# A change to a kernel

A Trainium2 kernel in raw Bass for eight cores. Each change is traced through the code before it is run; then its result is given, and at the end why.

## The inputs

From the reference program:

~~~python
kernel_name = 'mk_seq_preln_d1_jaxref_2048_f1e665'
def setup_inputs(seed: int = 0):
    np.random.seed(seed)
    _w = jnp.asarray
    def _L0_attn_setup():
        import math
        import jax, jax.numpy as jnp
        import numpy as np
        B, S, D, H, DH = (2, 2048, 2048, 16, 128)
        def _alibi_slopes(n):
            def pow2(m):
                start = 2 ** (-2 ** (-(math.log2(m) - 3)))
                return [start * start ** i for i in range(m)]
            if math.log2(n).is_integer():
                return pow2(n)
            c = 2 ** math.floor(math.log2(n))
            return pow2(c) + _alibi_slopes(2 * c)[0::2][:n - c]
        def _alibi_mask(n_heads, q_len, kv_len):
            slopes = jnp.asarray(np.array(_alibi_slopes(n_heads), dtype=np.float32))
            bias = slopes[:, None, None] * jnp.arange(kv_len, dtype=jnp.float32)[None, None, :]
            i = jnp.arange(q_len)[:, None]
            j = jnp.arange(kv_len)[None, :]
            causal = jnp.where(j > i, -jnp.inf, 0.0).astype(jnp.float32)
            return causal[None, :, :] + bias
        key = jax.random.key(seed)
        k1, k2, k3, k4, k5 = jax.random.split(key, 5)
        scale = 1.0 / math.sqrt(D)
        return {'resid_pre': jax.random.normal(k1, (B, S, D), dtype=jnp.float32), 'Wq': jax.random.normal(k2, (H * DH, D), dtype=jnp.float32) * scale, 'Wk': jax.random.normal(k3, (H * DH, D), dtype=jnp.float32) * scale, 'Wv': jax.random.normal(k4, (H * DH, D), dtype=jnp.float32) * scale, 'Wo': jax.random.normal(k5, (D, H * DH), dtype=jnp.float32) * scale}
    _L0_attn_in = _L0_attn_setup()
    def _L0_ffn_setup():
        import jax, jax.numpy as jnp
        import numpy as np
        ZERO_POINT = 128.0
        def _dequant(wq, scale):
            return (wq.astype(jnp.float32) - ZERO_POINT) * scale[:, None]
        key = jax.random.key(seed)
        ks = jax.random.split(key, 7)
        H, I = (2048, 8192)
        B, S = (2, 2048)
        hidden_state = jax.random.normal(ks[0], (B, S, H), dtype=jnp.float32)
        gate_w = jax.random.randint(ks[1], (I, H), 0, 256, dtype=jnp.int32)
        up_w = jax.random.randint(ks[2], (I, H), 0, 256, dtype=jnp.int32)
        down_w = jax.random.randint(ks[3], (H, I), 0, 256, dtype=jnp.int32)
        gate_scale = jax.random.uniform(ks[4], (I,), dtype=jnp.float32) * 0.02
        up_scale = jax.random.uniform(ks[5], (I,), dtype=jnp.float32) * 0.02
        down_scale = jax.random.uniform(ks[6], (H,), dtype=jnp.float32) * 0.02
        return {'hidden_state': hidden_state, 'gate_w': gate_w, 'gate_scale': gate_scale, 'up_w': up_w, 'up_scale': up_scale, 'down_w': down_w, 'down_scale': down_scale}
    _L0_ffn_in = _L0_ffn_setup()
    _d = {
        "L0_attn_resid_pre": _L0_attn_in["resid_pre"],
        "L0_attn_Wq": _L0_attn_in["Wq"],
        "L0_attn_Wk": _L0_attn_in["Wk"],
        "L0_attn_Wv": _L0_attn_in["Wv"],
        "L0_attn_Wo": _L0_attn_in["Wo"],
        "L0_ffn_gate_w": _L0_ffn_in["gate_w"],
        "L0_ffn_gate_scale": _L0_ffn_in["gate_scale"],
        "L0_ffn_up_w": _L0_ffn_in["up_w"],
        "L0_ffn_up_scale": _L0_ffn_in["up_scale"],
        "L0_ffn_down_w": _L0_ffn_in["down_w"],
        "L0_ffn_down_scale": _L0_ffn_in["down_scale"],
    }
    _x0 = _d["L0_attn_resid_pre"]
    _d["L0_attn_resid_pre"] = jax.random.normal(jax.random.fold_in(jax.random.key(seed), 1), (16, 2048, 2048), dtype=_x0.dtype)
    del _x0
    return _d
~~~

## The kernel

This version passes the check below. Parts that the changes do not touch are left out, as marked.

~~~python
import math
from contextlib import ExitStack
import numpy as np
import ml_dtypes
import concourse.bass as bass
import concourse.mybir as mybir
from concourse.bass_utils import run_bass_kernel_spmd
F32 = mybir.dt.float32
BF16 = mybir.dt.bfloat16
I32 = mybir.dt.int32
AX = mybir.AxisListType.X
ALU = mybir.AluOpType
AF = mybir.ActivationFunctionType
B, S, D, H, DH = 16, 2048, 2048, 16, 128
NC = 8
I = 8192
BL = B // NC
T = BL * S
DC = D // 128
ICN = I // 128
TT = T // 128
TB = T // 512
NQ = S // 128
NG = NQ // 4
TBS = S // 512
DB = D // 512
EPS = 1e-5
ISQ = 1.0 / math.sqrt(DH)
NEG = -1.0e30
CLIP = 1024.0
NHD = BL * H
NR = NHD * NQ
NU = 3 * TBS
QN = NU * 4
LNROW = NQ // 8
MAX_LAG = 1
EXP_LAG = 2
SCALE_LAG = 3
TURN_LAG = 4
V_LAG = 4
AV_LAG = 8
END_LAG = AV_LAG + 1
CH = tuple((qt + 4) // 4 for qt in range(NQ))
CH_UP = tuple(sum(CH[:qt]) for qt in range(NQ + 1))
GR = tuple((qt + 8) // 8 for qt in range(NQ))
GR_UP = tuple(sum(GR[:qt]) for qt in range(NQ + 1))
def chunks(row):
    return (row // NQ) * CH_UP[NQ] + CH_UP[row % NQ]
def groups(row):
    return (row // NQ) * GR_UP[NQ] + GR_UP[row % NQ]
def _room(qt):
    def width(lag):
        return ((qt - lag) % NQ + 1) * 128
    act = (CH[qt] * 0.18 + width(0) * 0.00083 + 0.48 + width(EXP_LAG) * 0.00084
           + GR[(qt - TURN_LAG) % NQ] * 0.17 + width(TURN_LAG) * 0.00083 + 0.3)
    dve = (CH[qt] * 0.15 + 0.1 + width(0) * 0.00106
           + 0.14 + width(MAX_LAG) * 0.00105
           + 0.35 + width(SCALE_LAG) * 0.00027 + 0.2)
    pe = 0.1 + width(0) * 0.00043 + width(TURN_LAG) * 0.00065
    if (qt - AV_LAG) % 4 == 0:
        pe += 0.21 * (((qt - AV_LAG) % NQ) + 4)
    return max(0.2, 1.1 * max(act, dve) - pe)
def _fill_table(first):
    room = [_room(qt) for qt in range(NQ)]
    total = sum(room[first:])
    table, done = [], 0.0
    for qt in range(NQ):
        steps = []
        for c in range(CH[qt]):
            if qt >= first:
                done += room[qt] / CH[qt]
            steps.append(min(QN, round(QN * done / total)))
        table.append(steps)
    table[NQ - 1][-1] = QN
    return table
FILL = _fill_table(0)
FILL_LATE = _fill_table(NQ // 2 - 2)
def filled(nh, qt, c):
    if nh == NHD - 1:
        return 0
    if qt < 0:
        return 0
    return (FILL_LATE if nh % H == H - 1 else FILL)[qt][c]
def units_in(row):
    if row < 0 or row >= NR:
        return range(0)
    nh, qt = row // NQ, row % NQ
    return range(filled(nh, qt - 1, -1) // 4, filled(nh, qt, -1) // 4)
def v_units_in(row):
    return [u for u in units_in(row) if u < TBS]
def left(n):
    nh, u = n // NU, n % NU
    if nh == 0:
        return 2 * TBS, TBS
    if u < TBS:
        return 0, nh * TBS + u + 1
    return nh * 2 * TBS + u - TBS + 1, 0
def av_group(row):
    g = row - AV_LAG
    return g // 4 if g >= 0 and g % 4 == 0 and g // 4 < NHD * NG else None
NWB = 6
PRO_EV = 2 * NQ + TBS
def pro_tile(tt, half):
    return 2 * tt + half + max(0, tt // 4 - 1)
def pro_v(tb):
    return 2 * min(4 * tb + 8, NQ) + tb
def turns(step):
    row = step - TURN_LAG
    out = [("p", g) for g in range(GR[row % NQ])] if 0 <= row < NR else []
    out += [("v", tb) for tb in v_units_in(step - V_LAG)]
    if BL > 1 and step < H * NQ:
        out += [("n", half) for half in range(2)
                if step % NQ == LNROW + 3 + half]
    return out
def in_first(turn):
    return turn == ("p", 0) or turn[0] == "n"
STEPS = NR + END_LAG
TURNS = [turns(step) for step in range(STEPS)]
TURN_UP = [PRO_EV + sum(len(t) for t in TURNS[:step]) for step in range(STEPS + 1)]
FIRST_UP = [PRO_EV + sum(in_first(k) for t in TURNS[:step] for k in t)
            for step in range(STEPS + 1)]
SECOND_UP = [sum(not in_first(k) for t in TURNS[:step] for k in t)
             for step in range(STEPS + 1)]
V_TURN = {(0, tb): pro_v(tb) + 1 for tb in range(TBS)}
N_TURN, N_FIRST = {}, {}
for _step in range(STEPS):
    for _k, (_kind, _n) in enumerate(TURNS[_step]):
        if _kind == "v":
            V_TURN[((_step - V_LAG) // NQ + 1, _n)] = TURN_UP[_step] + _k + 1
        if _kind == "n":
            N_TURN[_step // NQ] = TURN_UP[_step] + _k + 1
            N_FIRST[_step // NQ] = FIRST_UP[_step + 1]
def _alibi_slopes(n):
    def pow2(m):
        start = 2 ** (-(2 ** (-(math.log2(m) - 3))))
        return [start * start ** i for i in range(m)]
    if math.log2(n).is_integer():
        return pow2(n)
    c = 2 ** math.floor(math.log2(n))
    return pow2(c) + _alibi_slopes(2 * c)[0::2][: n - c]
def build_program():
    nc = bass.Bass("TRN2", target_bir_lowering=False)
    def dram(name, shape, dt, kind):
        return nc.dram_tensor(name, shape, dt, kind=kind).ap()
# ... lines 145 to 165 left out
    HW = D // 2
    JOBS = 6 * ICN
    JOBS_HEAD = -(-JOBS // NHD)
    def cast_job(ji):
        if ji < 4 * ICN:
            src, dst = ((wgi, wgbf), (wui, wubf))[(ji // 2) % 2]
            return src[ji // 4], dst[ji // 4], (ji % 2) * HW
        k = ji - 4 * ICN
        return wdi[k // 2], wdbf[k // 2], (k % 2) * HW
    with ExitStack() as ctx:
        def sem(name):
            return ctx.enter_context(nc.semaphore(name))
        def sems(name, n):
            return [sem(f"{name}{i}") for i in range(n)]
# ... lines 180 to 203 left out
        s_exp = sem("s_exp")
        s_rec = sem("s_rec")
        s_psc = sem("s_psc")
        s_tp = sem("s_tp")
        s_tpev = sem("s_tpev")
# ... lines 209 to 238 left out
        def sb(name, shape, dt, stack=ctx):
            return stack.enter_context(nc.sbuf_tensor(name, shape, dt))
# ... lines 241 to 254 left out
        with ExitStack() as pa:
# ... lines 256 to 260 left out
            SX = [sb(f"SX{i}", [128, max(S, D)], F32, pa) for i in range(3)]
            PP = [sb(f"PP{i}", [128, max(S, D)], BF16, pa) for i in range(3)]
            PT = sb("PT", [128, NQ, 512], BF16, pa)
# ... lines 264 to 269 left out
            pr_ps = [pa.enter_context(nc.psum_tensor(f"prps{i}", [128, 512], F32))
                     for i in range(2)]
            sc_ps = [pa.enter_context(nc.psum_tensor(f"scps{i}", [128, 512], F32))
                     for i in range(3)]
            tp_ps = [pa.enter_context(nc.psum_tensor(f"tpps{i}", [128, 8, 128], BF16))
                     for i in range(2)]
            z_ps = pa.enter_context(nc.psum_tensor("zps", [128, 512], F32))
        with ExitStack() as pbc:
# ... lines 278 to 280 left out
            with ExitStack() as pb:
# ... lines 282 to 286 left out
                o_ps = [pb.enter_context(nc.psum_tensor(f"ops{i}", [128, 512], F32))
                        for i in range(6)]
                tp2_ps = [pb.enter_context(
                    nc.psum_tensor(f"tp2ps{i}", [128, 8, 128], BF16))
                    for i in range(2)]
            with ExitStack() as pc:
# ... lines 293 to 297 left out
                ps8 = [pc.enter_context(nc.psum_tensor(f"ps8_{i}", [128, 512], F32))
                       for i in range(8)]
        def sv(j, n=1):
            return st[:, j:j + n]
        XB = SX + [xt]
        HC = DC // 2
        HS = S // 2
        LNS = 40
        def wait_attention(e):
            e.wait_ge(s_z, NHD * NG)
            e.wait_ge(s_zev, NHD * NG)
            e.wait_ge(s_tpev, FIRST_UP[STEPS])
            e.wait_ge(s_tpev1, SECOND_UP[STEPS])
            e.wait_ge(s_psc, NR)
            e.wait_ge(s_cast, JOBS)
            for i in range(2):
                e.wait_ge(s_zst[i], NHD * NG // 2 * 16)
                e.wait_ge(s_castst[i], JOBS // 2 * 16)
        def wait_norm2(e):
            e.wait_ge(s_o, TT * DB)
            e.wait_ge(s_norm2, TT)
            e.wait_ge(s_tpev2, 2 * TT)
            for i in range(3):
                e.wait_ge(s_x1st[i], len(range(i, TT, 3)) * 16)
            for i in range(2):
                e.wait_ge(s_xnst[i], TT // 2 * 16)
        with nc.Block() as block:
            @block.sync
            def _(e):
                def x_load(tt):
                    if tt >= 4:
                        e.wait_ge(s_norm, tt - 3)
                    e.dma_start(out=XB[tt % 4][:, :D],
                                in_=x[tt * 128:(tt + 1) * 128, :]
                                ).then_inc(s_xld[tt % 4], 16)
# ... lines 333 to 338 left out
                def blo_load(nh):
                    if nh >= 2:
                        e.wait_ge(s_x, chunks((nh - 1) * NQ))
                    e.dma_start(out=blo[nh % 2][:], in_=biasbi[nh % H][:, :HS]
                                ).then_inc(s_bias[nh % 2], 16)
                def bhi_load(nh):
                    if nh >= 1:
                        e.wait_ge(s_x, chunks(nh * NQ))
                    e.dma_start(out=bhi[:], in_=biasbi[nh % H][:, HS:]
                                ).then_inc(s_bhi, 16)
                def diag_load(nh, i):
                    if nh >= 1:
                        e.wait_ge(s_x, chunks((nh - 1) * NQ + (i + 1) * NQ // 2))
                    e.dma_start(out=diag[i][:],
                                in_=diagi[nh % H][:, i * HS:(i + 1) * HS]
                                ).then_inc(s_diag[i], 16)
                def z_load(zb):
                    if zb >= 2:
                        e.wait_ge(s_o, (zb - 1) * 4 * DB)
                    e.dma_start(out=z_sb[zb % 2][:],
                                in_=zs[:, :, zb * 512:(zb + 1) * 512]
                                .rearrange("h p t -> p h t")
                                ).then_inc(s_zld[zb % 2], 16)
                def xr_load(tt):
                    if tt >= 2:
                        e.wait_ge(s_oev, (tt - 1) * DB)
                    e.dma_start(out=xr[tt % 2][:],
                                in_=x[tt * 128:(tt + 1) * 128, :]
                                ).then_inc(s_xr[tt % 2], 16)
# ... lines 368 to 371 left out
                for row in range(STEPS + 1):
                    nh, qt = row // NQ, row % NQ
                    if row < NR and qt == 0:
                        if nh + 1 < NHD:
                            blo_load(nh + 1)
                        if nh >= 1:
                            bhi_load(nh)
                            diag_load(nh, 1)
                    if row < NR and qt == NQ // 2 and nh + 1 < NHD:
                        diag_load(nh + 1, 0)
                    if BL > 1 and nh < H and qt == 0:
                        tt = NQ + nh
                        e.wait_ge(s_norm, tt)
                        e.dma_start(out=xt[:], in_=x[tt * 128:(tt + 1) * 128, :]
                                    ).then_inc(s_xlds, 16)
                    if BL > 1 and nh < H and qt == LNROW + 5:
                        e.wait_ge(s_tpev, N_FIRST[nh])
                        e.dma_start(
                            out=xn1t[nh // 4][:, :, (nh % 4) * 128:
                                              (nh % 4 + 1) * 128],
                            in_=nst[:]).then_inc(s_nst, 16)
                    if BL > 1 and row == (H - 1) * NQ:
                        e.wait_ge(s_nst, (H - 1) * 16)
                        e.wait_ge(s_proj, H * NU)
                        for tb in range(TBS - 1):
                            e.dma_start(out=xnT[:, :, tb * 512:(tb + 1) * 512],
                                        in_=xn1t[tb]).then_inc(s_xn1[tb], 16)
                    if BL > 1 and row == (H - 1) * NQ + LNROW + 6:
                        e.wait_ge(s_nst, H * 16)
                        e.dma_start(out=xnT[:, :, (TBS - 1) * 512:S],
                                    in_=xn1t[TBS - 1]
                                    ).then_inc(s_xn1[TBS - 1], 16)
                    if row == min(H + 1, NHD - 1) * NQ:
                        if BL > 1:
                            e.wait_ge(s_nst, H * 16)
# ... lines 407 to 409 left out
                    g = av_group(row - 1)
                    if g is not None:
                        s, h, gq = g // (H * NG), (g // NG) % H, g % NG
                        e.wait_ge(s_zev, g + 1)
# ... lines 414 to 420 left out
                for tt in range(TT + 2):
                    if tt < TT:
# ... lines 423 to 426 left out
                        if tt + 2 < TT:
                            xr_load(tt + 2)
                        if tt % 4 == 3 and tt // 4 + 2 < TB:
                            z_load(tt // 4 + 2)
                    if tt >= 2:
# ... lines 432 to 444 left out
                def xn_load(tb):
                    if tb >= 2:
                        e.wait_ge(s_umm, (tb - 1) * ICN)
                    e.dma_start(out=xn2_sb[tb % 2][:], in_=xn2t[tb]
                                ).then_inc(s_xn[tb % 2], 16)
                def x1_load(n):
                    tb, dq, tc = n // (4 * DB), (n // 4) % DB, n % 4
                    if n >= 4:
                        e.wait_ge(s_res, n - 3)
                    e.dma_start(out=x1t[n % 4][:],
                                in_=x1s[(tb * 4 + tc) * 128:
                                        (tb * 4 + tc + 1) * 128,
                                        dq * 512:(dq + 1) * 512]
                                ).then_inc(s_x1r[n % 4], 16)
# ... lines 459 to 477 left out
            def _(e):
                def unit_bank(nh, n):
                    if nh == 0:
                        return (pr_ps + sc_ps)[n % 5]
                    return pr_ps[n % 2]
                def project(nh, u, lo, hi):
# ... lines 484 to 489 left out
                    if lo == 0:
                        e.wait_ge(s_w[w % 3], (w // 3 + 1) * 16)
                        if nh == 0:
                            if j < 2 and tb >= 2:
                                e.wait_ge(s_qkev, 2 * (tb - 2) + j + 1)
                            if j == 2 and tb >= 1:
                                e.wait_ge(s_vtev, tb)
                        if nh >= 1:
# ... lines 498 to 500 left out
                            if qk:
                                e.wait_ge(s_qkev, qk)
                        if nh >= H and nh % H == 0:
                            e.wait_ge(s_xn1[tb], 16)
                    for dc in range(lo, hi):
# ... lines 506 to 511 left out
                def fill(nh, q0, q1):
                    for q in range(q0, q1):
                        project(nh, q // 4, (q % 4) * DC // 4,
                                (q % 4 + 1) * DC // 4)
                def norm_transpose(bank, src, half):
                    for k in range(HC):
                        dc = half * HC + k
                        tp = e.transpose(out=bank[:, k, :],
                                         in_=src[:, dc * 128:(dc + 1) * 128],
                                         identity=id_bf[:])
                    tp.then_inc(s_tp, 1)
                def v_transpose(bank, nh, tb):
                    e.wait_ge(s_vtev, nh * TBS + tb + 1)
                    for k in range(4):
                        tp = e.transpose(
                            out=bank[:, k, :],
                            in_=vT[(nh * TBS + tb) % 4][:, k * 128:(k + 1) * 128],
                            identity=id_bf[:])
                    tp.then_inc(s_tp, 1)
                def p_transpose(row, g):
                    if g == 0:
                        e.wait_ge(s_tpev, FIRST_UP[row + TURN_LAG])
                    else:
                        e.wait_ge(s_tpev1, SECOND_UP[row + TURN_LAG])
                    e.wait_ge(s_psc, row + 1)
                    for k in range(min(8, row % NQ + 1 - g * 8)):
                        kc = g * 8 + k
                        tp = e.transpose(
                            out=tp_ps[g][:, k, :],
                            in_=PP[row % 3][:, kc * 128:(kc + 1) * 128],
                            identity=id_bf[:])
                    tp.then_inc(s_tp, 1)
                def other_transposes(step):
                    groups_now = sum(kind == "p" for kind, _ in TURNS[step])
                    first = FIRST_UP[step] + (groups_now >= 1)
                    second = SECOND_UP[step] + (groups_now == 2)
                    for kind, k in TURNS[step]:
                        if kind == "v":
                            e.wait_ge(s_tpev1, second)
                            v_transpose(tp_ps[1], (step - V_LAG) // NQ + 1, k)
                            second += 1
                        elif kind == "n":
                            e.wait_ge(s_tpev, first)
                            e.wait_ge(s_norm, NQ + step // NQ + 1)
                            norm_transpose(tp_ps[0], xnb, k)
                            first += 1
                def scores(row, c):
                    nh, qt = row // NQ, row % NQ
                    n = chunks(row) + c
                    w = min(512, (qt + 1) * 128 - c * 512)
                    if n >= 3:
                        e.wait_ge(s_x, n - 2)
                    e.matmul(out=sc_ps[n % 3][:, :w],
                             lhsT=qT[nh % 2][:, qt * 128:(qt + 1) * 128],
                             rhs=kT[nh % 2][:, c * 512:c * 512 + w],
                             start=True, stop=True).then_inc(s_sc, 1)
# ... lines 568 to 583 left out
                def pro_fill(tb, q0, q1):
                    e.wait_ge(s_tpev, pro_tile(4 * tb + 3, 1) + 1)
                    for q in range(q0, q1):
                        project(0, 3 * tb + q // 4, (q % 4) * DC // 4,
                                (q % 4 + 1) * DC // 4)
                e.wait_ge(s_const, 4 * 16)
                for tt in range(NQ):
                    e.wait_ge(s_norm, tt + 1)
                    for half in range(2):
                        n = pro_tile(tt, half)
                        if n >= 2:
                            e.wait_ge(s_tpev, n - 1)
                        norm_transpose(tp_ps[n % 2], PP[tt % 3], half)
                    if tt % 4 == 3 and tt >= 7:
                        n = pro_v(tt // 4 - 1)
                        e.wait_ge(s_tpev, n - 1)
# ... lines 600 to 605 left out
                for row in range(STEPS):
                    nh, qt = row // NQ, row % NQ
                    turn = row - TURN_LAG
                    groups_now = GR[turn % NQ] if 0 <= turn < NR else 0
                    if row < NR and qt % 4 == 0:
                        e.wait_ge(s_qkev, 2 * TBS if nh == 0 else
                                  nh * 2 * TBS + TBS + qt // 4 + 1)
                    for c in range(CH[qt] if row < NR else 1):
                        if row < NR:
                            scores(row, c)
                            before = filled(nh, qt, c - 1) if c else \
                                filled(nh, qt - 1, -1)
                            fill(nh + 1, before, filled(nh, qt, c))
                        if c == 0 and av_group(row) is not None:
                            values(av_group(row))
                        if c < groups_now:
                            p_transpose(turn, c)
                    if groups_now == 2 and (row >= NR or CH[qt] == 1):
                        p_transpose(turn, 1)
                    other_transposes(row)
                e.wait_ge(s_x, chunks(NR))
                e.wait_ge(s_tpev, FIRST_UP[STEPS])
                e.wait_ge(s_tpev1, SECOND_UP[STEPS])
                e.wait_ge(s_zev, NHD * NG)
                e.wait_ge(s_wo, 16)
                def norm2_transpose(tt):
                    e.wait_ge(s_norm2, tt + 1)
                    for half in range(2):
                        if tt >= 1:
                            e.wait_ge(s_tpev2, 2 * tt - 1 + half)
                        for k in range(HC):
                            dc = half * HC + k
                            tp = e.transpose(
                                out=tp2_ps[half][:, k, :],
                                in_=xnb2[tt % 2][:, dc * 128:(dc + 1) * 128],
                                identity=id_bf[:])
                        tp.then_inc(s_tp2, 1)
# ... lines 643 to 661 left out
                for tb in range(TB):
# ... lines 663 to 692 left out
                    for dq in range(DB):
# ... lines 694 to 699 left out
                        for ic in range(ICN):
                            nd = p * (ICN // DB) + ic // DB
                            if ic % DB == 0:
                                e.wait_ge(s_wd[nd % NWB],
                                          (nd // NWB + 1) * 16)
                            if dq == 0 and ic == ICN - 4:
                                e.wait_ge(s_h, (tb + 1) * ICN)
                            for tc in range(4):
# ... lines 708 to 716 left out
            def _(e):
                def ln_stats(tt, src):
                    a = LNS + (tt % 3) * 28
                    for j in range(DB):
                        e.bn_stats(out=sv(a + 6 * j, 6),
                                   in_=src[:, j * 512:(j + 1) * 512]
                                   ).then_inc(s_bn, 1)
                    e.wait_ge(s_bn, (tt + 1) * DB)
                    e.bn_aggr(out=sv(a + 24, 2), in_=sv(a, 6 * DB)
                              ).then_inc(s_stat, 1)
                def ln_apply(tt, src, dst):
                    a = LNS + (tt % 3) * 28
                    e.wait_ge(s_rstd, tt + 1)
                    e.tensor_scalar(out=dst[:, :D], in0=src[:, :D],
                                    scalar1=sv(a + 24), scalar2=sv(a + 27),
                                    op0=ALU.subtract, op1=ALU.mult
                                    ).then_inc(s_norm, 1)
                def v_copy(nh, tb, unit):
                    m = nh * TBS + tb
                    e.wait_ge(s_proj, unit + 1)
                    if m >= 4:
                        e.wait_ge(s_tp, V_TURN[((m - 4) // TBS, (m - 4) % TBS)])
                    bank = (pr_ps + sc_ps)[unit % 5] if nh == 0 else pr_ps[unit % 2]
                    e.tensor_copy(out=vT[m % 4][:], in_=bank[:]
                                  ).then_inc(s_vtev, 1)
                def pro_stats(tt):
                    e.wait_ge(s_xld[tt % 4], (tt // 4 + 1) * 16)
                    ln_stats(tt, XB[tt % 4])
                pro_stats(0)
                pro_stats(1)
                for tt in range(NQ):
                    if tt + 2 < NQ:
                        pro_stats(tt + 2)
                    if tt >= 3:
                        e.wait_ge(s_tp, pro_tile(tt - 3, 1) + 1)
                    ln_apply(tt, XB[tt % 4], PP[tt % 3])
                    if tt % 4 == 2 and tt >= 6:
                        v_copy(0, tt // 4 - 1, 3 * (tt // 4 - 1))
                v_copy(0, TBS - 1, 3 * (TBS - 1))
                def biased(row, c):
                    nh, qt = row // NQ, row % NQ
                    n = chunks(row) + c
                    w = min(512, (qt + 1) * 128 - c * 512)
                    e.wait_ge(s_relu, n + 1)
                    if c == 0:
                        if row >= 3:
                            e.wait_ge(s_exp, row - 2)
                        if qt == 0:
                            e.wait_ge(s_bias[nh % 2], (nh // 2 + 1) * 16)
                        if qt == NQ // 2:
                            e.wait_ge(s_bhi, (nh + 1) * 16)
                        if qt % (NQ // 2) == 0:
                            e.wait_ge(s_diag[qt // (NQ // 2)], (nh + 1) * 16)
                    plain = w if c + 1 < CH[qt] else w - 128
                    at = c * 512
                    if plain:
                        half = blo[nh % 2] if at < HS else bhi
                        op = e.scalar_tensor_tensor(
                            out=SX[row % 3][:, at:at + plain],
                            in0=sc_ps[n % 3][:, :plain], scalar=2.0 * CLIP,
                            in1=half[:, at % HS:at % HS + plain],
                            op0=ALU.min, op1=ALU.add)
                    if plain < w:
                        da = (qt % (NQ // 2)) * 128
                        op = e.scalar_tensor_tensor(
                            out=SX[row % 3][:, qt * 128:(qt + 1) * 128],
                            in0=sc_ps[n % 3][:, plain:w], scalar=2.0 * CLIP,
                            in1=diag[qt // (NQ // 2)][:, da:da + 128],
                            op0=ALU.min, op1=ALU.add)
                    op.then_inc(s_x, 1)
                def row_max(row):
                    e.wait_ge(s_x, chunks(row + 1))
                    if row >= 4:
                        e.wait_ge(s_exp, row - 3)
                    e.tensor_reduce(out=sv((row % 4) * 4),
                                    in_=SX[row % 3][:, :(row % NQ + 1) * 128],
                                    axis=AX, op=ALU.max, negate=True
                                    ).then_inc(s_max, 1)
                def p_scale(row):
                    a = (row % 4) * 4
                    w = (row % NQ + 1) * 128
                    e.wait_ge(s_exp, row + 1)
                    e.reciprocal(out=sv(a + 2), in_=sv(a + 1)
                                 ).then_inc(s_rec, 1)
                    e.wait_ge(s_rec, row + 1)
                    e.tensor_scalar(out=PP[row % 3][:, :w],
                                    in0=PP[row % 3][:, :w],
                                    scalar1=sv(a + 2), scalar2=None,
                                    op0=ALU.mult).then_inc(s_psc, 1)
                def p_place2(row):
                    qt = row % NQ
                    w = qt - 7
                    j = qt % 4
                    e.wait_ge(s_tp, TURN_UP[row + TURN_LAG] + 2)
                    if row // 4 >= 1:
                        e.wait_ge(s_z, row // 4)
                    e.tensor_copy(out=PT[:, 8:8 + w, j * 128:(j + 1) * 128],
                                  in_=tp_ps[1][:, :w, :]).then_inc(s_tpev1, 1)
                def v_place(n, nh, tb):
                    e.wait_ge(s_tp, n)
                    if nh >= 2:
                        e.wait_ge(s_z, (nh - 1) * NG)
                    e.tensor_copy(out=vv[nh % 2][:, tb * 4:(tb + 1) * 4, :],
                                  in_=tp_ps[1][:, :4, :]).then_inc(s_tpev1, 1)
                def z_copy(g):
                    e.wait_ge(s_z, g + 1)
                    if g >= 2:
                        e.wait_ge(s_zst[g % 2], (g // 2) * 16)
                    e.tensor_copy(out=zst[g % 2][:], in_=z_ps[:]
                                  ).then_inc(s_zev, 1)
                for row in range(STEPS):
                    nh, qt = row // NQ, row % NQ
                    for tb in v_units_in(row - 1):
                        vh = (row - 1) // NQ + 1
                        v_copy(vh, tb, vh * NU + tb)
                    if row < NR:
                        biased(row, 0)
                    if 0 <= row - MAX_LAG < NR:
                        row_max(row - MAX_LAG)
                    if row < NR and CH[qt] >= 2:
                        biased(row, 1)
                    if 0 <= row - SCALE_LAG < NR:
                        p_scale(row - SCALE_LAG)
                    turn = row - TURN_LAG
                    if 0 <= turn < NR and GR[turn % NQ] == 2:
                        p_place2(turn)
                    if row < NR:
                        for c in range(2, CH[qt]):
                            biased(row, c)
                    if av_group(row) is not None:
                        z_copy(av_group(row))
                    for k, (kind, m) in enumerate(TURNS[row]):
                        if kind == "v":
                            v_place(TURN_UP[row] + k + 1, (row - V_LAG) // NQ + 1, m)
                    if BL > 1 and nh < H and qt == LNROW:
                        e.wait_ge(s_xlds, (nh + 1) * 16)
                        ln_stats(NQ + nh, xt)
                    if BL > 1 and nh < H and qt == LNROW + 2:
                        if nh >= 1:
                            e.wait_ge(s_tp, N_TURN[nh - 1])
                        ln_apply(NQ + nh, xt, xnb)
                wait_attention(e)
                def norm2_apply(tt):
                    a = LNS + (tt % 2) * 28
                    e.wait_ge(s_rstd2, tt + 1)
                    if tt >= 2:
                        e.wait_ge(s_tp2, 2 * (tt - 1))
                    e.tensor_scalar(out=xnb2[tt % 2][:], in0=x1[tt % 3][:],
                                    scalar1=sv(a + 24), scalar2=sv(a + 27),
                                    op0=ALU.subtract, op1=ALU.mult
                                    ).then_inc(s_norm2, 1)
                for tt in range(TT):
                    a = LNS + (tt % 2) * 28
                    e.wait_ge(s_xr[tt % 2], (tt // 2 + 1) * 16)
                    if tt >= 3:
                        e.wait_ge(s_x1st[tt % 3], (tt // 3) * 16)
                    for db in range(DB):
                        n = tt * DB + db
                        e.wait_ge(s_o, n + 1)
                        e.tensor_tensor(out=x1[tt % 3][:, db * 512:(db + 1) * 512],
                                        in0=o_ps[n % 6][:],
                                        in1=xr[tt % 2][:, db * 512:(db + 1) * 512],
                                        op=ALU.add).then_inc(s_oev, 1)
                    for db in range(DB):
                        e.wait_ge(s_oev, tt * DB + db + 1)
                        e.bn_stats(out=sv(a + 6 * db, 6),
                                   in_=x1[tt % 3][:, db * 512:(db + 1) * 512]
                                   ).then_inc(s_bn2, 1)
                    e.wait_ge(s_bn2, (tt + 1) * DB)
                    if tt >= 2:
                        e.wait_ge(s_norm2, tt - 1)
                    e.bn_aggr(out=sv(a + 24, 2), in_=sv(a, 6 * DB)
                              ).then_inc(s_stat2, 1)
                    if tt >= 1:
                        norm2_apply(tt - 1)
                norm2_apply(TT - 1)
                for tb in range(TB):
                    for ic in range(ICN):
# ... lines 895 to 897 left out
                        e.scalar_tensor_tensor(
# ... lines 899 to 901 left out
                            in1=h_sb[:, ic * 512:(ic + 1) * 512],
                            op0=ALU.mult, op1=ALU.mult).then_inc(s_h, 1)
                    if tb == 0:
                        wait_norm2(e)
                        e.wait_ge(s_const, 5 * 16)
                    for dq in range(DB):
                        p = tb * DB + dq
                        e.wait_ge(s_dmm, (p + 1) * ICN)
                        for tc in range(4):
# ... lines 911 to 913 left out
                            e.tensor_tensor(
                                out=ost[n % 4][:],
                                in0=ps8[(dq % 2) * 4 + tc][:],
                                in1=dscb_sb[:, dq * 512:(dq + 1) * 512],
                                op=ALU.mult).then_inc(s_dev, 1)
                        for tc in range(4):
                            n = p * 4 + tc
# ... lines 921 to 926 left out
            def _(e):
                def ln_rstd(tt):
                    a = LNS + (tt % 3) * 28
                    e.wait_ge(s_stat, tt + 1)
                    if tt >= 3:
                        e.wait_ge(s_norm, tt - 2)
                    e.activation(out=sv(a + 26), in_=sv(a + 25), func=AF.Ln,
                                 bias=cv[:, 0:1], scale=1.0).then_inc(s_ln, 1)
                    e.wait_ge(s_ln, tt + 1)
                    e.activation(out=sv(a + 27), in_=sv(a + 26), func=AF.Exp,
                                 bias=0.0, scale=-0.5).then_inc(s_rstd, 1)
                def qk_copy(nh, j, tb, unit):
                    e.wait_ge(s_proj, unit + 1)
                    dst = (qT, kT)[j][nh % 2]
                    bank = (pr_ps + sc_ps)[unit % 5] if nh == 0 else pr_ps[unit % 2]
                    e.activation(out=dst[:, tb * 512:(tb + 1) * 512],
                                 in_=bank[:], func=AF.Copy,
                                 scale=(ISQ, 1.0)[j]).then_inc(s_qkev, 1)
                def p_place(row):
                    qt = row % NQ
                    w = min(8, qt + 1)
                    j = qt % 4
                    e.wait_ge(s_tp, TURN_UP[row + TURN_LAG] + 1)
                    if row // 4 >= 1:
                        e.wait_ge(s_z, row // 4)
                    e.activation(out=PT[:, :w, j * 128:(j + 1) * 128],
                                 in_=tp_ps[0][:, :w, :], func=AF.Copy
                                 ).then_inc(s_tpev, 1)
                def pro_v_place(tb):
                    n = pro_v(tb)
                    e.wait_ge(s_tp, n + 1)
                    e.activation(out=vv[0][:, tb * 4:(tb + 1) * 4, :],
                                 in_=tp_ps[n % 2][:, :4, :], func=AF.Copy
                                 ).then_inc(s_tpev, 1)
                def n_place(n, nh, half):
                    e.wait_ge(s_tp, n)
                    if nh >= 1:
                        e.wait_ge(s_nst, nh * 16)
                    e.activation(out=nst[:, half * HC:(half + 1) * HC, :],
                                 in_=tp_ps[0][:, :HC, :], func=AF.Copy
                                 ).then_inc(s_tpev, 1)
                def relu(row, c):
                    n = chunks(row) + c
                    w = min(512, (row % NQ + 1) * 128 - c * 512)
                    e.wait_ge(s_sc, n + 1)
                    e.activation(out=sc_ps[n % 3][:, :w], in_=sc_ps[n % 3][:, :w],
                                 func=AF.Relu, bias=CLIP, scale=1.0
                                 ).then_inc(s_relu, 1)
                def exps(row):
                    a = (row % 4) * 4
                    w = (row % NQ + 1) * 128
                    e.wait_ge(s_max, row + 1)
                    if row >= 3:
                        e.wait_ge(s_tp, TURN_UP[row - 3 + TURN_LAG]
                                  + GR[(row - 3) % NQ])
                    if row >= 4:
                        e.wait_ge(s_rec, row - 3)
                    e.activation(out=PP[row % 3][:, :w], in_=SX[row % 3][:, :w],
                                 func=AF.Exp, bias=sv(a), scale=1.0,
                                 accum_out=sv(a + 1)).then_inc(s_exp, 1)
                e.wait_ge(s_const, 4 * 16)
                ln_rstd(0)
                ln_rstd(1)
                for tt in range(NQ):
                    if tt + 2 < NQ:
                        ln_rstd(tt + 2)
                    for half in range(2):
                        n = pro_tile(tt, half)
                        e.wait_ge(s_tp, n + 1)
                        e.activation(
                            out=xnT[:, half * HC:(half + 1) * HC,
                                    tt * 128:(tt + 1) * 128],
                            in_=tp_ps[n % 2][:, :HC, :], func=AF.Copy
                        ).then_inc(s_tpev, 1)
                    tb = tt // 4 - 1
                    if tt % 4 == 3 and tt >= 7:
                        pro_v_place(tb)
                        qk_copy(0, 0, tb, 3 * tb + 1)
                    if tt % 4 == 0 and tt >= 8:
                        qk_copy(0, 1, tb - 1, 3 * (tb - 1) + 2)
                qk_copy(0, 1, TBS - 2, 3 * (TBS - 2) + 2)
                for j in range(2):
                    qk_copy(0, j, TBS - 1, 3 * (TBS - 1) + j + 1)
                pro_v_place(TBS - 1)
                for row in range(STEPS):
                    nh, qt = row // NQ, row % NQ
                    turn = row - TURN_LAG
                    for u in units_in(row - 1):
                        if u >= TBS:
                            ph = (row - 1) // NQ + 1
                            qk_copy(ph, u // TBS - 1, u % TBS, ph * NU + u)
                    if row < NR:
                        relu(row, 0)
                    if 0 <= row - EXP_LAG < NR:
                        exps(row - EXP_LAG)
                    if 0 <= turn < NR:
                        p_place(turn)
                    if row < NR:
                        for c in range(1, CH[qt]):
                            relu(row, c)
                    for k, (kind, half) in enumerate(TURNS[row]):
                        if kind == "n":
                            n_place(TURN_UP[row] + k + 1, nh, half)
                    if BL > 1 and nh < H and qt == LNROW + 1:
                        ln_rstd(NQ + nh)
                wait_attention(e)
                def norm2_place(tt):
                    for half in range(2):
                        e.wait_ge(s_tp2, 2 * tt + half + 1)
                        if tt >= 2:
                            e.wait_ge(s_xnst[tt % 2], (tt // 2) * 16)
                        e.activation(out=xs2[tt % 2][:, half * HC:(half + 1) * HC, :],
                                     in_=tp2_ps[half][:, :HC, :], func=AF.Copy
                                     ).then_inc(s_tpev2, 1)
                for tt in range(TT):
                    a = LNS + (tt % 2) * 28
                    e.wait_ge(s_stat2, tt + 1)
                    e.activation(out=sv(a + 26), in_=sv(a + 25), func=AF.Ln,
                                 bias=cv[:, 0:1], scale=1.0).then_inc(s_ln2, 1)
                    e.wait_ge(s_ln2, tt + 1)
                    e.activation(out=sv(a + 27), in_=sv(a + 26), func=AF.Exp,
                                 bias=0.0, scale=-0.5).then_inc(s_rstd2, 1)
                    if tt >= 2:
                        norm2_place(tt - 2)
                def wd_load(nd):
                    if nd >= NWB:
                        e.wait_ge(s_dmm, (nd - NWB + 1) * DB)
                    e.dma_start(out=wd_sb[nd % NWB][:], in_=wdbf[nd % ICN]
                                ).then_inc(s_wd[nd % NWB], 16)
                NWD = TB * ICN
                e.wait_ge(s_o, TT * DB)
                for tb in range(TB):
# ... lines 1059 to 1068 left out
                            norm2_place(TT - 2)
                            norm2_place(TT - 1)
                        if n == 4:
                            wait_norm2(e)
                            for nd in range(NWB):
                                wd_load(nd)
                    for nd in range(tb * ICN + NWB,
                                    min((tb + 1) * ICN + NWB, NWD)):
                        wd_load(nd)
            @block.gpsimd
            def _(e):
                def cast_load(ji):
                    src, dst, at = cast_job(ji)
                    if ji >= 2:
                        e.wait_ge(s_cast, ji - 1)
                    e.dma_start(out=cstg[ji % 2][:], in_=src[:, at:at + HW]
                                ).then_inc(s_castld[ji % 2], 16)
                def cast(ji):
                    src, dst, at = cast_job(ji)
                    e.wait_ge(s_castld[ji % 2], (ji // 2 + 1) * 16)
                    if ji >= 2:
                        e.wait_ge(s_castst[ji % 2], (ji // 2) * 16)
                    e.tensor_scalar(out=cbf[ji % 2][:], in0=cstg[ji % 2][:],
                                    scalar1=-128.0, scalar2=1.0, op0=ALU.add,
                                    op1=ALU.mult).then_inc(s_cast, 1)
                    if ji + 2 < JOBS:
                        cast_load(ji + 2)
                    e.wait_ge(s_cast, ji + 1)
                    e.dma_start(out=dst[:, at:at + HW], in_=cbf[ji % 2][:]
                                ).then_inc(s_castst[ji % 2], 16)
                def w_load(w):
                    if w >= 3:
                        ph, pj = (w - 3) // 3, w % 3
                        e.wait_ge(s_proj, ph * NU + (NU if ph == 0
                                                     else (pj + 1) * TBS))
                    e.dma_start(out=wr[w % 3][:], in_=wqkv[w % (3 * H)]
                                ).then_inc(s_w[w % 3], 16)
                e.wait_ge(s_xld[1], 16)
                for w in range(3):
                    w_load(w)
                e.wait_ge(s_xld[3], (NQ // 4) * 16)
                cast_load(0)
                cast_load(1)
                w_next = 3
                ji = 0
                for nh in range(NHD):
                    for part in range(3):
                        while w_next < min(3 * NHD, 3 * nh + 6 + part):
                            w_load(w_next)
                            w_next += 1
                        stop = min(JOBS, nh * JOBS_HEAD
                                   + (part + 1) * JOBS_HEAD // 3)
                        while ji < stop:
                            cast(ji)
                            ji += 1
                e.wait_ge(s_proj, NHD * NU)
                e.dma_start(out=wo_sb, in_=woh).then_inc(s_wo, 16)
                wait_attention(e)
                for n in range(TB * ICN):
                    ic = n % ICN
                    if n >= 3:
                        e.wait_ge(s_gmm, n - 2)
                        e.wait_ge(s_umm, n - 2)
                    e.dma_start(out=wg_sb[n % 3][:], in_=wgbf[ic]
                                ).then_inc(s_gu[n % 3], 16)
                    e.dma_start(out=wu_sb[n % 3][:], in_=wubf[ic]
                                ).then_inc(s_gu[n % 3], 16)
    return nc
def _prep_inputs(inputs):
    f = lambda name: np.asarray(inputs[name], dtype=np.float32)
    x = f("L0_attn_resid_pre")
    def heads(w):
        return w.reshape(H, 128, DC, 128).transpose(0, 3, 2, 1).reshape(H, 128, D)
    wqkv = np.stack([heads(f("L0_attn_Wv")), heads(f("L0_attn_Wq")),
                     heads(f("L0_attn_Wk"))], axis=1).reshape(3 * H, 128, D)
    woh = f("L0_attn_Wo").reshape(D, H, 128).transpose(2, 1, 0).reshape(128, H * D)
    def chunks_of(w):
        return np.ascontiguousarray(
            np.asarray(w).reshape(ICN, 128, DC, 128).transpose(0, 3, 2, 1)
        ).reshape(ICN, 128, D)
    wdi = np.ascontiguousarray(
        np.asarray(inputs["L0_ffn_down_w"]).reshape(DB, 512, ICN // DB, DB, 128)
        .transpose(0, 2, 4, 3, 1)).reshape(ICN, 128, D)
    base = {
        "wqkv": np.ascontiguousarray(wqkv),
        "woh": np.ascontiguousarray(woh),
        "wgi": chunks_of(inputs["L0_ffn_gate_w"]),
        "wui": chunks_of(inputs["L0_ffn_up_w"]),
        "wdi": wdi,
        "gsc": np.ascontiguousarray(f("L0_ffn_gate_scale").reshape(ICN, 128).T),
        "usc": np.ascontiguousarray(f("L0_ffn_up_scale").reshape(ICN, 128).T),
        "idbf": np.eye(128, dtype=ml_dtypes.bfloat16),
        "cvec": np.broadcast_to(
            np.array([EPS] + [0.0] * 7, dtype=np.float32)[None, :],
            (128, 8)).copy(),
    }
    j = np.arange(S, dtype=np.float32)
    slopes = np.array(_alibi_slopes(H), dtype=np.float32)
    base["biasbi"] = np.broadcast_to(
        (slopes[:, None] * j[None, :] - np.float32(CLIP))[:, None, :],
        (H, 128, S)).copy()
    base["dscb"] = np.broadcast_to(f("L0_ffn_down_scale")[None, :],
                                   (128, D)).copy()
    ahead = np.arange(S)[None, :] % 128 > np.arange(128)[:, None]
    base["diagi"] = np.where(ahead[None], np.float32(NEG), base["biasbi"]
                             ).astype(np.float32)
    return x, base
# ... lines 1176 to 1189 left out
~~~

## The check

Each version is built for the chip and then run in the instruction-level simulator with its race detector on. The run must end, and the outputs must be finite and agree with the reference within bounds. A version can fail by a data race, a semaphore race, a deadlock, NaN or inf, wrong values, a read of memory that it has not written, or a refusal by the build. The simulator fills memory that was never written with NaN and refuses most reads of bytes that still belong to an earlier tile.

## Change 1, to the kernel above

~~~diff
--- before.py
+++ after.py
@@ -88,6 +88,12 @@
     return range(filled(nh, qt - 1, -1) // 4, filled(nh, qt, -1) // 4)
 def v_units_in(row):
     return [u for u in units_in(row) if u < TBS]
+def free_step(w):
+    ph, j = (w - 3) // 3, w % 3
+    if ph == 0:
+        return -1
+    return min(row for row in range((ph - 1) * NQ, ph * NQ)
+               if filled(ph - 1, row % NQ, -1) >= (j + 1) * TBS * 4)
 def left(n):
     nh, u = n // NU, n % NU
     if nh == 0:
@@ -792,17 +798,11 @@
                                     in_=SX[row % 3][:, :(row % NQ + 1) * 128],
                                     axis=AX, op=ALU.max, negate=True
                                     ).then_inc(s_max, 1)
-                def p_scale(row):
+                def p_recip(row):
                     a = (row % 4) * 4
-                    w = (row % NQ + 1) * 128
                     e.wait_ge(s_exp, row + 1)
                     e.reciprocal(out=sv(a + 2), in_=sv(a + 1)
                                  ).then_inc(s_rec, 1)
-                    e.wait_ge(s_rec, row + 1)
-                    e.tensor_scalar(out=PP[row % 3][:, :w],
-                                    in0=PP[row % 3][:, :w],
-                                    scalar1=sv(a + 2), scalar2=None,
-                                    op0=ALU.mult).then_inc(s_psc, 1)
                 def p_place2(row):
                     qt = row % NQ
                     w = qt - 7
@@ -836,7 +836,7 @@
                     if row < NR and CH[qt] >= 2:
                         biased(row, 1)
                     if 0 <= row - SCALE_LAG < NR:
-                        p_scale(row - SCALE_LAG)
+                        p_recip(row - SCALE_LAG)
                     turn = row - TURN_LAG
                     if 0 <= turn < NR and GR[turn % NQ] == 2:
                         p_place2(turn)
@@ -980,7 +980,7 @@
                         e.wait_ge(s_tp, TURN_UP[row - 3 + TURN_LAG]
                                   + GR[(row - 3) % NQ])
                     if row >= 4:
-                        e.wait_ge(s_rec, row - 3)
+                        e.wait_ge(s_psc, row - 3)
                     e.activation(out=PP[row % 3][:, :w], in_=SX[row % 3][:, :w],
                                  func=AF.Exp, bias=sv(a), scale=1.0,
                                  accum_out=sv(a + 1)).then_inc(s_exp, 1)
@@ -1109,18 +1109,24 @@
                 e.wait_ge(s_xld[3], (NQ // 4) * 16)
                 cast_load(0)
                 cast_load(1)
+                def p_scale(row):
+                    w = (row % NQ + 1) * 128
+                    e.wait_ge(s_rec, row + 1)
+                    e.tensor_scalar(out=PP[row % 3][:, :w], in0=PP[row % 3][:, :w],
+                                    scalar1=sv((row % 4) * 4 + 2), scalar2=1.0,
+                                    op0=ALU.mult, op1=ALU.mult).then_inc(s_psc, 1)
                 w_next = 3
                 ji = 0
-                for nh in range(NHD):
-                    for part in range(3):
-                        while w_next < min(3 * NHD, 3 * nh + 6 + part):
-                            w_load(w_next)
-                            w_next += 1
-                        stop = min(JOBS, nh * JOBS_HEAD
-                                   + (part + 1) * JOBS_HEAD // 3)
-                        while ji < stop:
-                            cast(ji)
-                            ji += 1
+                for step in range(NR + SCALE_LAG):
+                    nh, qt = step // NQ, step % NQ
+                    if step >= SCALE_LAG:
+                        p_scale(step - SCALE_LAG)
+                    while w_next < 3 * NHD and free_step(w_next) < step:
+                        w_load(w_next)
+                        w_next += 1
+                    while ji < min(JOBS, (step + 1) * JOBS // NR):
+                        cast(ji)
+                        ji += 1
                 e.wait_ge(s_proj, NHD * NU)
                 e.dma_start(out=wo_sb, in_=woh).then_inc(s_wo, 16)
                 wait_attention(e)
~~~

### Trace

1. The hunks, in order.
 - `free_step(w)` is new and runs only at build time. It indexes `filled` for head `ph - 1`.
 - `p_scale` on VectorE becomes `p_recip`. It keeps `wait_ge(s_exp)` and the reciprocal into `sv(a + 2)` with `s_rec`, and loses the `s_rec` wait and the in-place multiply of `PP[row % 3]` with `s_psc`.
 - The VectorE step loop calls `p_recip` at the same place.
 - `exps` on ScalarE replaces `wait_ge(s_rec, row - 3)` with `wait_ge(s_psc, row - 3)`.
 - GpSimd gains `p_scale`, and its head/part loop becomes a loop over `NR + SCALE_LAG` steps holding `p_scale`, `w_load` and `cast`.

2. Constants. BL = 2, NHD = 32, NQ = 16, NR = 512, TBS = 4, NU = 12, QN = 48, JOBS = 6 * 64 = 384, STEPS = 512 + 9 = 521.

3. `free_step`. For w = 3, 4, 5, ph = 0 gives -1. For w = 6, ph = 1 and j = 0, rows 0..15 are searched for `filled >= 16`; for j = 2 the need is 48. `table[NQ - 1][-1] = QN` makes row 15 satisfy that in both tables, so `min` is never empty. The largest w is 95, so ph = 30 and the search uses head 29; the zero that `filled` returns for head 31 is never met. Results do not decrease with w, so the in-order `while` never strands a later load.

4. Is `wr[w % 3]` overwritten while TensorE still reads it? The text of `w_load` is unchanged: `e.wait_ge(s_proj, ph * NU + (NU if ph == 0 else (pj + 1) * TBS))`. For w = 6 that is 12 + 4 = 16, the end of the four V units of head 1. The build-time step decides only when GpSimd stands at this wait. The wait guards the buffer.

5. Who writes what `p_scale` on GpSimd reads? `sv(a + 2)` comes from `p_recip(row)`, whose completion raises `s_rec` to row + 1, and `e.wait_ge(s_rec, row + 1)` meets exactly that. `PP[row % 3]` comes from `exps(row)`. GpSimd does not wait on `s_exp` itself, but VectorE waited `s_exp >= row + 1` before issuing the reciprocal, so its completion implies the exponentials landed. VectorE is the only incrementer of `s_rec` and GpSimd the only one of `s_psc`, each in row order.

6. Can `sv(a + 2)` be overwritten before GpSimd reads it? Row 4 shares the slot of row 0. `p_recip(4)` waits `s_exp >= 5`; `exps(4)` waits `s_psc >= 1`, which is completion of `p_scale(0)`. For row 511 the same chain reaches row 507. The changed wait by itself is enough for this; a wait on `s_rec` by itself would have ordered only the reciprocal.

7. Did the replaced wait protect something else? It kept `accum_out=sv(a + 1)` of row 4 behind the read by `p_recip(0)`. `s_psc >= 1` implies `p_scale(0)` completed, and that was issued after `s_rec >= 1`. The old protection is contained in the new wait.

8. Reuse of PP. `exps(3)` writes `PP[0]` after `wait_ge(s_tp, TURN_UP[4] + GR[0])`, the transposes of row 0. `p_transpose` waits `s_psc >= row + 1`, so the scale of row 0 precedes its transpose, which precedes the rewrite. The prologue uses PP only before `exps(0)`, and `p_scale(0)` follows `exps(0)`. No open access remains.

9. The removed VectorE block carried `wait_ge(s_rec, row + 1)`, a wait on its own reciprocal. Its only VectorE reader of `sv(a + 2)` went with it. The Trainium skill's VectorE page warns that a same-engine read after write needs a semaphore; the remaining neighbours (`biased`, `p_place2`) touch neither that column nor PP. The next write of the column is ordered by step 6.

10. Deadlock: can a `w_load` on GpSimd wait for TensorE work that itself waits for a later `p_scale`? At step s GpSimd has issued scales through row s - 3, and then waits for projections that end at TensorE row s - 1 or earlier. TensorE row s - 1 transposes row s - 5, needing `s_psc >= s - 4`; this is already issued. Its scores reach `biased(s - 1)`, which waits for `exps(s - 4)`, which waits for `p_scale(s - 8)`. Unit copies at the front of ScalarE step s - 1 need still earlier rows. Everything needed lies behind GpSimd.

11. The other direction: `p_scale(s - 3)` stands before the loads of step s. Take a load for w = 3(nh + 1) + 2 with free row 16nh - 1, issued at s = 16nh. The scale of row 16nh - 3 needs the reciprocal at VectorE step 16nh, which follows `biased(16nh, 0)`. TensorE issues `scores(16nh, 0)` before any `fill` of that row, so the new weights are not needed first. The scale of the following step comes after the load. No cycle closes.

12. First and last trips. At step 0, w = 3, 4, 5 wait `s_proj >= 12`, which the prologue supplies without GpSimd scales. Steps 0, 1, 2 give cast limits 0, 1, 2. At a middle step 255 the limit is 192. At step 511 it is 384, so `wait_attention` gets `s_cast = 384`. Step 514 runs `p_scale(511)`; VectorE runs `p_recip(511)` at its step 514, below 521, so `s_psc = 512` is reached. `cast` waits only on its own DMAs and counts.

13. Casting on the same queue: `cast(ji)` waits its load and the store two jobs back, and the store waits `s_cast >= ji + 1`. Buffers are `cstg` and `cbf`, disjoint by name from PP. The wait of the last scale does not move any semaphore count.

14. Legality. The operands are SBUF bf16 with an SBUF [128, 1] scalar and the immediate 1.0; GpSimd touches no PSUM here. Its passing `cast` already uses `tensor_scalar` with mult. The Trainium skill's GPSIMD page says core k serves partitions 16k..16k+15, and every operand here stays on its own partition; a product by 1.0 adds no change of value. The Trainium skill does not say anything against mixing a pointer scalar and an immediate.

15. `wo_sb` is loaded after the loop, behind `s_proj`, now no earlier than the last scale; TensorE still waits `s_wo`. Sync lines 407 to 409 are left out, and no printed line there depends on the moved work.

16. Weighing: no fault was found. The riskiest new access is the GpSimd read of `sv(a + 2)` against the reciprocal four rows later, closed by `e.wait_ge(s_psc, row - 3)` in `exps`. The remaining doubt is a builder rule for the mixed scalars. The forecast is that this version passes.

Verdict before the run: it passes the check (chance of passing: 87 in 100).

### Result

The version passed the check. It also gave the right result on a Trainium2 chip.

## Why change 1 passed

A near version deadlocked:

~~~text
DeadlockException: Deadlock detected!
simulate(): machine quiescent with 5 timeline(s) still parked — deadlock:
  Core 0: PE waits for PL, PL waits for PE.
  Core 0: PE is stuck at I-10774 (EventSemaphore, just before kernel.py:539): s_psc (Sem138) is 244 and must be >= 245. PL I-72438 (TensorScalarPtr, kernel.py:1109) would add 1, but comes 10 instructions after I-72428, where PL is stuck; 267 more instructions would add to it.
[cut]
~~~

From that version to this one:

~~~diff
--- before.py
+++ after.py
@@ -89,4 +89,10 @@
 def v_units_in(row):
     return [u for u in units_in(row) if u < TBS]
+def free_step(w):
+    ph, j = (w - 3) // 3, w % 3
+    if ph == 0:
+        return -1
+    return min(row for row in range((ph - 1) * NQ, ph * NQ)
+               if filled(ph - 1, row % NQ, -1) >= (j + 1) * TBS * 4)
 def left(n):
     nh, u = n // NU, n % NU
@@ -1116,5 +1122,5 @@
                     if step >= SCALE_LAG:
                         p_scale(step - SCALE_LAG)
-                    while w_next < min(3 * NHD, 3 * nh + 6 + qt // 6):
+                    while w_next < 3 * NHD and free_step(w_next) < step:
                         w_load(w_next)
                         w_next += 1
~~~

Moving `p_scale` to GpSimd puts it in one program order with `w_load`, which waits for TensorE projections, while `p_transpose` waits for `s_psc`. The easiest break is therefore a load placed before a scale that TensorE needs to finish those projections.

The near version shows it. TensorE waited for `s_psc` to reach 245, which is `p_scale(244)`, due at step 247; GpSimd was parked ten instructions earlier. Its load limit `3 * nh + 6 + qt // 6` becomes 52 at step 246 (nh 15, qt 6), admitting w = 51, which waits `s_proj` >= 16 * 12 + 4 = 196, the V units of head 16. Head 15 fills from `FILL_LATE`, which starts only at qt 6, so those units had not ended when TensorE stood at row 248. The message does not name GpSimd's wait, but it says that PL waits for PE, and the distance fits: after that load's `s_proj` wait come its DMA, the seven instructions of the step's one cast, the `s_rec` wait and, tenth, the multiply of `p_scale(244)`.

The line that differs, `free_step(w_next) < step`, admits a load only when its units are scheduled at TensorE row step - 1 or earlier. That row needs `s_psc` >= step - 4, and `p_scale(step - 3)` is already issued. The deciding rule, that an engine parked at a wait cannot issue its later increments, comes from the code order and the message. Data stay ordered: `exps` waits `s_psc >= row - 3` before the statistics slot is reused.

The trace in hindsight. The forecast was right. Step 10 decided it: it followed `free_step` from the load back to the scales TensorE needs, and its counts (s - 5, s - 4, s - 8) recount correctly. Step 11 covered the opposite direction. The result settles the doubt left in steps 14 and 16: the build accepted GpSimd's `tensor_scalar` with one pointer scalar and an immediate, and the chip gave right values. Step 15 touched left-out sync lines, but nothing rested on them.

To carry over. When work that another engine waits for moves onto a queue that also holds blocking loads, check for each load that the row ending its wait needs only increments already issued before it, using the latest-starting schedule table (here `FILL_LATE`).
